# A change to a kernel

A Trainium2 kernel in raw Bass. Each change is traced through the code before it is run; then its result is given, and at the end why.

## The inputs

From the reference program:

~~~python
kernel_name = 'mk_gnn_ffn_d4_gnn_r8_e359c9'
~~~

The reference program's inputs, by name, type and shape:

~~~text
x: float32 [1250, 1024]
src: int32 [20000]
dst: int32 [20000]
edge_type_8: int32 [20000]
edge_weight: float32 [20000]
L0_gnn_rms_w: float32 [1024]
L0_gnn_W_down: float32 [1024, 256]
L0_gnn_Wl: float32 [256, 256]
L0_gnn_Wr: float32 [256, 256]
L0_gnn_att: float32 [4, 64]
L0_gnn_W_up: float32 [256, 1024]
L0_ffn_W_in: float32 [1024, 512]
L0_ffn_b_in: float32 [512]
L0_ffn_W_out: float32 [512, 1024]
L0_ffn_b_out: float32 [1024]
L1_gnn_weight: float32 [8, 1024, 1024]
L1_gnn_root: float32 [1024, 1024]
L1_gnn_bias: float32 [1024]
L1_gnn_w_gate: float32 [2048, 1024]
L1_gnn_b_gate: float32 [1024]
L1_ffn_ternary_weight: int32 [1024, 1024]
L1_ffn_bias: float32 [1024]
L1_ffn_act_scale: float32 []
L2_gnn_W: float32 [1024, 1024]
L2_gnn_a: float32 [1, 2048]
L2_ffn_clip_x: float32 [1]
L2_ffn_clip_down: float32 [1]
L2_ffn_w_gate: float32 [352, 1024]
L2_ffn_w_up: float32 [352, 1024]
L2_ffn_w_down: float32 [1024, 352]
L3_gnn_wenc: float32 [500, 1024]
L3_gnn_benc: float32 [500]
L3_gnn_wdec: float32 [1024, 500]
L3_gnn_bdec: float32 [1024]
L3_gnn_conv_weight: float32 [500, 500]
L3_gnn_lin_weight: float32 [500, 500]
L3_ffn_w1: float32 [8, 1024, 512]
L3_ffn_b1: float32 [8, 512]
L3_ffn_w2: float32 [8, 512, 1024]
L3_ffn_b2: float32 [8, 1024]
L3_ffn_wr: float32 [1024, 8]
L3_ffn_br: float32 [8]
~~~

## The kernel

This version passes the check below. Parts that the changes do not touch are left out, as marked.

~~~python
from contextlib import ExitStack
import concourse.bass as bass
from concourse import mybir
F32 = mybir.dt.float32
BF16 = mybir.dt.bfloat16
F32R = mybir.dt.float32r
I32 = mybir.dt.int32
ALU = mybir.AluOpType
ACT = mybir.ActivationFunctionType
AX = mybir.AxisListType
RMAX = bass.bass_isa.ReduceOp.max
N = 1250
R = 125
T = N // R
D = 1024
KC = D // 128
E = 20000
EP = E // R
SLOT = 128
LANES = 8
NT = -(-((E + T * (SLOT - 1)) // SLOT) // LANES) * LANES
# ... lines 22 to 28 left out
SRC, DST, YROW, CROW, LOC, WGT, TYP, REC = 0, 1, 2, 3, 4, 5, 6, 8
def semaphore(nc, st, name, pool_dma=False):
    s = nc.alloc_semaphore(name)
    def give_back():
        if pool_dma:
            nc.gpsimd.dma_reset(range(s.num, s.num + 1))
        nc.gpsimd.sem_clear(s)
        nc.release_semaphore(s)
    st.callback(give_back)
    return s
def lanes(nc, st, name, n=2, pool_dma=False):
    return [semaphore(nc, st, f"{name}{u}", pool_dma) for u in range(n)]
def steps(eng, n, body, after=0):
    first = isinstance(after, int) and after == 0
    if first:
        body(0)
    with eng.Fori(1 if first else 0, n) as i:
        body(i)
def unless_first(eng, sem, value):
    if not (isinstance(value, int) and value == 0):
        eng.wait_ge(sem, value)
def make_constants(nc, K, edge_inputs):
    with ExitStack() as st:
        sem = lambda n: semaphore(nc, st, n)
# ... lines 53 to 76 left out
def sort_edges(nc, K, key, pay, tile_node, table, name, beside=None):
    with ExitStack() as st:
        sb = lambda n, s, d=F32: st.enter_context(nc.sbuf_tensor(f"{name}_{n}", s, d))
        sem = lambda n: semaphore(nc, st, f"{name}_{n}")
        key_f = sb("key_f", [R, EP])
        group = sb("group", [R, EP])
# ... lines 83 to 210 left out
        def body(i):
            for u in range(LANES):
                unless_first(pool, self.lane_sent[u], i * 16)
                pool.tensor_copy(self.lane[:, u, :], self.pay[:, ds(i * LANES + u, 1), :].rearrange("p a c -> p (a c)")
                                 ).then_inc(self.lane_full[u], 1)
                pool.wait_ge(self.lane_full[u], i + 1)
                pool.sem_inc(self.sending, 1)
                pool.indirect_dma_start(self.table[:, :],
                                        bass.IndirectOffsetOnAxis(ap=self.lane[:, u, REC:REC + 1], axis=0),
                                        self.lane[:, u, 0:REC], None).then_inc(self.lane_sent[u], 16)
# ... lines 221 to 230 left out
def products_of_halves(pe, out, lefts, rights, start=True, stop=True):
    todo = [(a, b) for left, right in zip(lefts, rights)
            for a, b in ((left[0], right[0]), (left[0], right[1]), (left[1], right[0]))]
    for n, (a, b) in enumerate(todo):
        last = pe.matmul(out, a, b, start=start and n == 0, stop=stop and n == len(todo) - 1)
    return last
# ... lines 237 to 251 left out
    dh, dl, qh, ql, rest, part = temps
# ... lines 253 to 275 left out
    high, low, rest, part = temps
# ... lines 277 to 296 left out
    q, high, rest = work[:, 0, :], work[:, 1, :], work[:, 2, :]
# ... lines 298 to 307 left out
    for half, part in ((sd_high, high), (sd_high, out), (sd_low, high), (sd_low, out)):
# ... lines 309 to 312 left out
def normalize(nc, K, XT, name, rms=None, prefetch=(), magnitude=None, precise=False, table=None,
              beside=None):
    with ExitStack() as st:
        sb = lambda n, s, d=F32: st.enter_context(nc.sbuf_tensor(f"{name}_{n}", s, d))
        sem = lambda n: semaphore(nc, st, f"{name}_{n}")
# ... lines 318 to 323 left out
        temps, top, most = sb("temps", [R, 6, T]), sb("top", [R, 2, T]), sb("most", [128, 1])
# ... lines 325 to 332 left out
        rows_full, turned, emptied, stored = (lanes(nc, st, f"{name}_{n}")
                                              for n in ("rows_full", "turned", "emptied", "stored"))
# ... lines 335 to 447 left out
                def step(i):
                    for u in range(2):
                        unless_first(pe, emptied[u], i)
                        pe.wait_ge(rows_full[u], i + 1)
                        for k in range(KC):
                            last = pe.transpose(ps[u][:, k // 4, (k % 4) * R:(k % 4 + 1) * R],
                                                rows[:, u, 128 * k:128 * (k + 1)], K.ident[0:R, 0:R])
                        last.then_inc(turned[u], 1)
# ... lines 456 to 480 left out
        sb = lambda n, s, d=F32: st.enter_context(nc.sbuf_tensor(f"{name}_{n}", s, d))
# ... lines 482 to 487 left out
        fetched = lanes(nc, st, f"{name}_fetched")
        left_full, multiplied, consumed, stored = (lanes(nc, st, f"{name}_{n}")
                                                   for n in ("left_full", "multiplied", "consumed", "stored"))
# ... lines 491 to 497 left out
                def step(i):
                    for u in range(2):
                        unless_first(act, multiplied[u], i)
                        for n, a in enumerate(lhs):
                            last = act.activation(left[n][:, u, :, :], a[:, :, ds((i * 2 + u) * R, R)], ACT.Copy)
                        last.then_inc(left_full[u], 1)
# ... lines 504 to 508 left out
                def step(i):
                    for u in range(2):
                        unless_first(pe, consumed[u], i)
                        pe.wait_ge(left_full[u], i + 1)
                        for b in range(banks):
                            cols = slice(512 * b, min(width, 512 * (b + 1)))
                            todo = [(n, k) for n, a in enumerate(lhs) for k in range(a.shape[1])]
                            for n, k in todo:
                                last = pe.matmul(ps[u][:, cols], left[n][:, u, k, :], weights[n][:, k, cols],
                                                 start=(n, k) == todo[0], stop=(n, k) == todo[-1])
                        last.then_inc(multiplied[u], 1)
# ... lines 520 to 522 left out
                def step(i):
                    for u in range(2):
                        dve.drain()
                        if tables:
                            unless_first(dve, stored[u], i * (16 * len(tables)))
                        if fetch is not None:
                            dve.wait_ge(fetched[u], (i + 1) * 16)
                        dve.wait_ge(multiplied[u], i + 1)
                        consume(dve, i * 2 + u, u, ps[u], out, rows_in).then_inc(consumed[u], 1)
# ... lines 532 to 554 left out
def columns_product(nc, name, XTs, weights, chunk, n_chunks, finish, loaded=(), prefetch=(), cols=COLS,
                    beside=None, then=None):
    with ExitStack() as st:
        sem = lambda n: semaphore(nc, st, f"{name}_{n}")
        ps = [st.enter_context(nc.psum_tensor(f"{name}_ps{u}", [128, 512], F32)) for u in range(4)]
        multiplied, finished = sem("multiplied"), sem("finished")
# ... lines 561 to 593 left out
def turn_matrices(nc, K, name, jobs, loaded=()):
    with ExitStack() as st:
        sem = lambda n: semaphore(nc, st, f"{name}_{n}")
# ... lines 597 to 621 left out
def edge_pass(nc, K, name, records, tile_node, gathers, prepare, build, products, absorb, width,
              middle=None, setup=None, pairs=False):
    with ExitStack() as st:
        sem = lambda n: semaphore(nc, st, f"{name}_{n}")
# ... lines 626 to 629 left out
        fetching, indexed = sem("fetching"), lanes(nc, st, f"{name}_indexed", LANES)
        gathered = lanes(nc, st, f"{name}_gathered", LANES, pool_dma=True)
        prepared, middled, built, multiplied = (lanes(nc, st, f"{name}_{n}", LANES) for n in
                                                ("prepared", "middled", "built", "multiplied"))
        absorbed = lanes(nc, st, f"{name}_absorbed")
        STEPS = NT // LANES
        with nc.Block() as block:
            @block.gpsimd
            def _(pool):
                def step(i):
# ... lines 640 to 651 left out
            def _(dve):
# ... lines 653 to 671 left out
                def take(i, u, b):
                    dve.drain()
                    dve.wait_ge(multiplied[u], i + 1)
                    absorb(dve, b, ps[u % 2]).then_inc(absorbed[u % 2], 1)
                def body(i, last):
# ... lines 677 to 704 left out
            def _(pe):
                def step(i):
                    for u in range(LANES):
                        unless_first(pe, absorbed[u % 2], i * (LANES // 2) + u // 2)
                        lead = u - u % 2 if pairs else u
                        pe.wait_ge(built[lead] if build is not None else middled[u], i + 1)
                        pe.wait_ge(gathered[u], (i + 1) * (16 * n_cols))
                        products(pe, u, ps[u % 2]).then_inc(multiplied[u], 1)
                steps(pe, STEPS, step)
def turn_rows(nc, K, name, produce, cp, chunks, dst):
    with ExitStack() as st:
        rows = st.enter_context(nc.sbuf_tensor(f"{name}_rows", [R, 2, cp * chunks], F32))
        ps = [st.enter_context(nc.psum_tensor(f"{name}_ps{u}", [128, 2, 512], F32)) for u in range(2)]
        rows_full, turned, emptied = (lanes(nc, st, f"{name}_{n}") for n in ("rows_full", "turned", "emptied"))
        with nc.Block() as block:
            @block.vector
            def _(dve):
                def step(i):
                    for u in range(2):
                        unless_first(dve, turned[u], i)
                        produce(dve, i * 2 + u, rows[:, u, :]).then_inc(rows_full[u], 1)
                steps(dve, T // 2, step)
            @block.tensor
            def _(pe):
                def step(i):
                    for u in range(2):
                        unless_first(pe, emptied[u], i)
                        pe.wait_ge(rows_full[u], i + 1)
                        for k in range(chunks):
                            last = pe.transpose(ps[u][0:cp, k // 4, (k % 4) * R:(k % 4 + 1) * R],
                                                rows[:, u, cp * k:cp * (k + 1)], K.ident[0:R, 0:R])
                        last.then_inc(turned[u], 1)
# ... lines 737 to 748 left out
def largest(nc, K, name, src, out):
    with ExitStack() as st:
        part = st.enter_context(nc.sbuf_tensor(f"{name}_part", [128, 1], F32))
# ... lines 752 to 764 left out
def quantize(nc, K, name, src, scale, whole, low=None, limits=None):
# ... lines 766 to 790 left out
def on_vector(nc, body, name="v"):
# ... lines 792 to 838 left out
def attention_layer(nc, K, I):
    HID, H = 256, 4
    HD = HID // H
    with ExitStack() as st:
        sb = lambda n, s, d=F32: st.enter_context(nc.sbuf_tensor(f"l0_{n}", s, d))
        sem = lambda n: semaphore(nc, st, f"l0_{n}")
# ... lines 845 to 855 left out
        with ExitStack() as s2:
            XT = s2.enter_context(nc.sbuf_tensor("l0_XT", [128, KC, N], F32))
            hT = s2.enter_context(nc.sbuf_tensor("l0_hT", [128, 2, N], F32))
# ... lines 859 to 862 left out
            part = lambda n: lambda pool: send.run(pool, cuts[n], cuts[n + 1])
# ... lines 864 to 878 left out
        with ExitStack() as s2:
# ... lines 880 to 884 left out
            top = sb2("top", [R, H])
# ... lines 886 to 923 left out
        with ExitStack() as s2:
            sb2 = lambda n, s, d=F32: s2.enter_context(nc.sbuf_tensor(f"l0w_{n}", s, d))
# ... lines 926 to 936 left out
        with ExitStack() as s2:
            sb2 = lambda n, s, d=F32: s2.enter_context(nc.sbuf_tensor(f"l0b_{n}", s, d))
# ... lines 939 to 1037 left out
def spread_to_edges(nc, K, name, records, tile_node, values, dst):
    w = dst.shape[2]
    STEPS = NT // (2 * PACK)
    with ExitStack() as st:
# ... lines 1042 to 1045 left out
        hot, turned, ready, multiplied, kept = (lanes(nc, st, f"{name}_{n}")
                                                for n in ("hot", "turned", "ready", "multiplied", "kept"))
        with nc.Block() as block:
# ... lines 1049 to 1068 left out
            def _(pe):
                def turn(i, v):
# ... lines 1071 to 1075 left out
                def multiply(i, v):
# ... lines 1077 to 1084 left out
                    last.then_inc(multiplied[v], 1)
# ... lines 1086 to 1098 left out
            def _(act):
                def step(i):
                    for v in range(2):
                        unless_first(act, multiplied[v], i)
                        act.wait_ge(turned[v], i + 1)
                        act.activation(turned_hot[:, v, :], ps_turn[v][:, :], ACT.Copy).then_inc(ready[v], 1)
                steps(act, STEPS, step)
def quantized_ffn(nc, K, I):
    F = 512
    with ExitStack() as st:
        sb = lambda n, s, d=F32: st.enter_context(nc.sbuf_tensor(f"f0_{n}", s, d))
        weights_in = semaphore(nc, st, "f0_weights_in")
# ... lines 1111 to 1116 left out
        hT = sb("hT", [128, 4, N])
        temps = sb("temps", [128, 6, 4])
        wide_temps = hT[:, :, :].rearrange("p c n -> p (c n)")
        def scale_16(amax, scale, back):
            def body(dve):
                dve.tensor_scalar(amax[:, :], amax[:, :], 1e-8, None, ALU.max)
                dve.drain()
                divide(dve, 32767.0, amax[:, :], scale[:, :], [temps[:, n, 0:1] for n in range(6)])
                dve.tensor_scalar(amax[:, :], amax[:, :], back, None, ALU.mult)
            return body
        with ExitStack() as s2:
            sb2 = lambda n, s, d=F32: s2.enter_context(nc.sbuf_tensor(f"f0_{n}", s, d))
            XT = sb2("XT", [128, KC, N])
            w_in = sb2("w_in", [128, KC, F])
            part, inverse = sb2("part", [128, F]), sb2("inverse", [128, F])
# ... lines 1132 to 1136 left out
            reduced, shared, quantized = (semaphore(nc, s2, f"f0_{n}") for n in ("reduced", "shared", "quantized"))
            with nc.psum_tensor("f0_ps", [128, 512], F32) as ps, nc.Block() as block:
                @block.vector
                def _(dve):
# ... lines 1141 to 1146 left out
                    dve.nop().then_inc(quantized, 1)
# ... lines 1148 to 1156 left out
                def _(pool):
                    pool.wait_ge(reduced, 1)
                    pool.partition_all_reduce(col_max[:, :], part[:, :], 128, RMAX).then_inc(shared, 1)
# ... lines 1160 to 1166 left out
            high, low = sb2("high", [128, KC, N], BF16), sb2("low", [128, KC, N], BF16)
# ... lines 1168 to 1194 left out
def relational_layer(nc, K, I):
    M = NR + 2
    with ExitStack() as st:
        Y = K.scratch("Y", [M * N, D])
        inv_edge = st.enter_context(nc.sbuf_tensor("l1_inv_edge", [SLOT, NT, 1], F32))
        with ExitStack() as s2:
# ... lines 1201 to 1206 left out
            w_in, w_used = lanes(nc, s2, "l1_w_in"), lanes(nc, s2, "l1_w_used")
            walking = semaphore(nc, s2, "l1_walking")
# ... lines 1209 to 1213 left out
            high_full, left_full, multiplied, copied, stored, w_split = (
                lanes(nc, s2, f"l1_{n}") for n in ("high_full", "left_full", "multiplied", "copied", "stored", "w_split"))
            H = T // 2
# ... lines 1217 to 1221 left out
            c_fetching = semaphore(nc, s2, "l1_c_fetching")
            with nc.Block() as block:
# ... lines 1224 to 1248 left out
                def _(sp):
                    def store(r, v):
                        with sp.Fori(0, H) as i:
                            for u in range(2):
                                sp.wait_ge(copied[u], before(r, v, i) + 1)
                                sp.wait_ge(K.edges_in, 64)
                                sp.dma_start(Y[ds(r * N + (i * 2 + u) * R, R), v * HD:(v + 1) * HD], out[:, u, :]
                                             ).then_inc(stored[u], 16)
                    def load(r, v, src, next_v):
                        sp.wait_ge(w_split[v], r + 1)
                        sp.wait_ge(K.edges_in, 64)
                        sp.dma_start(w[:, :, :], src[:, :, next_v * HD:(next_v + 1) * HD]).then_inc(w_in[next_v], 16)
# ... lines 1261 to 1274 left out
                    for u in range(2):
                        sp.wait_ge(stored[u], 16 * M * 2 * H)
                @block.scalar
                def _(act):
                    def high(i, u):
                        act.activation(left_high[:, u, :, :], XT[:, :, ds((i * 2 + u) * R, R)], ACT.Copy
                                       ).then_inc(high_full[u], 1)
                    def matrix(r):
                        for v in range(2):
                            def step(i, following):
                                for u in range(2):
                                    unless_first(act, stored[u], before(r, v, i) * 16)
                                    act.wait_ge(multiplied[u], before(r, v, i) + 1)
                                    act.activation(out[:, u, :], ps[u][:, :], ACT.Copy).then_inc(copied[u], 1)
                                    high(following, u)
                            first = isinstance(r, int) and v == 0
# ... lines 1291 to 1299 left out
                def _(pe):
                    def matrix(r):
                        for v in range(2):
                            pe.wait_ge(w_split[v], r + 1)
                            pe.sem_inc(walking, 1)
                            def step(i):
                                for u in range(2):
                                    unless_first(pe, copied[u], before(r, v, i))
                                    pe.wait_ge(left_full[u], before(r, v, i) + 1)
                                    products_of_halves(pe, ps[u][:, :],
                                                       [(left_high[:, u, k, :], left_low[:, u, k, :]) for k in range(KC)],
                                                       [(w_high[:, v, k, :], w_low[:, v, k, :]) for k in range(KC)]
                                                       ).then_inc(multiplied[u], 1)
                            steps(pe, H, step, after=r * 2 + v)
                            pe.nop().then_inc(w_used[v], 1)
                    steps(pe, M, matrix)
                @block.vector
                def _(dve):
                    def split_w(v, chunks):
# ... lines 1319 to 1321 left out
                        for c in chunks:
                            last = dve.tensor_tensor(w_low[:, v, c, :], w[:, c, :], w_high[:, v, c, :].bitcast(F32),
                                                     ALU.subtract)
                        return last
                    def low(r, v, i, u):
                        dve.wait_ge(high_full[u], before(r, v, i) + 1)
                        dve.tensor_tensor(left_low[:, u, :, :], XT[:, :, ds((i * 2 + u) * R, R)],
                                          left_high[:, u, :, :].bitcast(F32), ALU.subtract).then_inc(left_full[u], 1)
                    def matrix(r, last_matrix):
                        for v in range(2):
# ... lines 1332 to 1334 left out
                            for i in (H - 2, H - 1):
                                for u in range(2):
# ... lines 1337 to 1339 left out
                                    if i == H - 2 and u == 0:
                                        dve.wait_ge(w_in[1 - v], (r + v + 1) * 16)
# ... lines 1342 to 1346 left out
                    dve.wait_ge(w_in[0], 16)
# ... lines 1348 to 1353 left out
        bias = st.enter_context(nc.sbuf_tensor("l1_bias", [R, D], F32))
        b_gate = st.enter_context(nc.sbuf_tensor("l1_b_gate", [R, D], F32))
        w_gate = st.enter_context(nc.sbuf_tensor("l1_w_gate", [128, KC, D], F32))
        gate_in = semaphore(nc, st, "l1_gate_in")
# ... lines 1358 to 1398 left out
def ternary_ffn(nc, K, I):
    with ExitStack() as st:
        sb = lambda n, s, d=F32: st.enter_context(nc.sbuf_tensor(f"f1_{n}", s, d))
        weights_in = semaphore(nc, st, "f1_weights_in")
        wT = sb("wT", [128, KC, D], BF16)
        bias = sb("bias", [R, D])
        scale, inverse = sb("scale", [128, 1]), sb("inverse", [128, 1])
        q = sb("q", [128, KC, N], BF16)
        with ExitStack() as s2:
            sb2 = lambda n, s, d=F32: s2.enter_context(nc.sbuf_tensor(f"f1_{n}", s, d))
# ... lines 1409 to 1415 left out
            def body(dve):
                dve.wait_ge(weights_in, 48)
                dve.tensor_scalar(scale[:, :], scale[:, :], 1e-5, None, ALU.max)
                dve.tensor_scalar(w_b[:, :, :], w_i[:, :, :], -1.0, None, ALU.add)
                dve.drain()
                dve.reciprocal(inverse[:, :], scale[:, :])
# ... lines 1422 to 1430 left out
def graph_attention_layer(nc, K, I):
    with ExitStack() as st:
        sb = lambda n, s, d=F32: st.enter_context(nc.sbuf_tensor(f"l2_{n}", s, d))
        weights_in = semaphore(nc, st, "l2_weights_in")
        W = D + 2
        HR, AL = K.scratch("HR", [N, W]), K.scratch("AL", [N, 1])
        with ExitStack() as s2:
            sb2 = lambda n, s, d=F32: s2.enter_context(nc.sbuf_tensor(f"l2_{n}", s, d))
# ... lines 1439 to 1456 left out
        with ExitStack() as s2:
            sb2 = lambda n, s, d=F32: s2.enter_context(nc.sbuf_tensor(f"l2_{n}", s, d))
# ... lines 1459 to 1481 left out
        low = sb("low", [R, T, D])
# ... lines 1483 to 1499 left out
def gated_ffn(nc, K, I):
    F, FP = 352, 88
    FC = F // FP
    with ExitStack() as st:
        sb = lambda n, s, d=F32: st.enter_context(nc.sbuf_tensor(f"f2_{n}", s, d))
        weights_in = semaphore(nc, st, "f2_weights_in")
# ... lines 1506 to 1514 left out
        with ExitStack() as s2:
            sb2 = lambda n, s, d=F32: s2.enter_context(nc.sbuf_tensor(f"f2_{n}", s, d))
# ... lines 1517 to 1524 left out
            def body(dve):
                for w, q, m, p in ((w_g, q_g, m_g, FP), (w_u, q_u, m_u, FP), (w_d, q_d, m_d, 128)):
                    n = w.shape[1]
                    quantize_rows(dve, w[:, :, :], m[:, :], w[:, :, :], inv[0:p, 0:n])
                    dve.tensor_copy(q[:, :, :], w[:, :, :])
                    dve.tensor_scalar(m[:, :], m[:, :], 1.0 / 127, None, ALU.mult)
                    dve.drain()
# ... lines 1532 to 1538 left out
        def scale_8(amax, clip, inverse):
            def body(dve):
                dve.tensor_scalar(amax[:, :], amax[:, :], clip, 1.0 / 127, ALU.mult, ALU.mult)
                dve.drain()
                dve.reciprocal(inverse, amax[:, :])
            return body
        with ExitStack() as s2:
            sb2 = lambda n, s, d=F32: s2.enter_context(nc.sbuf_tensor(f"f2_{n}", s, d))
# ... lines 1547 to 1571 left out
def convolution_layer(nc, K, I):
    M, MP, MC = 500, 125, 4
    with ExitStack() as st:
        sb = lambda n, s, d=F32: st.enter_context(nc.sbuf_tensor(f"l3_{n}", s, d))
# ... lines 1576 to 1581 left out
        with ExitStack() as s2:
            sb2 = lambda n, s, d=F32: s2.enter_context(nc.sbuf_tensor(f"l3_{n}", s, d))
            hT = sb2("hT", [MP, MC, N])
            with ExitStack() as s3:
# ... lines 1586 to 1588 left out
                weights_in = semaphore(nc, s3, "l3_weights_in")
# ... lines 1590 to 1607 left out
                columns_product(nc, "l3_enc", [XT[:, :, :]], [w_encT[:, :, :]], MP, MC,
                                lambda act, m, c0, c1, p: act.activation(hT[:, m, c0:c1], p, ACT.Sigmoid,
                                                                         bias=b_enc[:, m:m + 1]))
# ... lines 1611 to 1637 left out
def expert_ffn(nc, K, I):
    NE, F, FC = 8, 512, 4
    ROWS = 2 * R
    GROUPS = -(-((N + NE * (ROWS - 1)) // ROWS) // 2) * 2
    S = 2 * GROUPS
    with ExitStack() as st:
        sb = lambda n, s, d=F32: st.enter_context(nc.sbuf_tensor(f"f3_{n}", s, d))
# ... lines 1645 to 1649 left out
        ids = sb("ids", [R, S], I32)
        expert = sb("expert", [1, GROUPS], I32)
        with ExitStack() as s2:
            sb2 = lambda n, s, d=F32: s2.enter_context(nc.sbuf_tensor(f"f3_{n}", s, d))
# ... lines 1654 to 1656 left out
            weights_in = semaphore(nc, s2, "f3_weights_in")
# ... lines 1658 to 1661 left out
            logit, first, one = sb2("logit", [R, T, NE]), sb2("first", [R, T, NE]), sb2("one", [R, T])
# ... lines 1663 to 1666 left out
            def choose(dve):
                dve.tensor_reduce(one[:, :], logit[:, :, :], AX.X, ALU.max)
                dve.drain()
                dve.tensor_tensor(logit[:, :, :], logit[:, :, :], wide(one[:, :]), ALU.subtract)
                dve.drain()
                dve.tensor_scalar(gate[:, :, :], logit[:, :, :], 0.0, None, ALU.is_equal)
                dve.memset(one[:, :], 0.0)
                dve.drain()
                for e in range(NE):
                    here = first[:, :, e:e + 1].rearrange("p t a -> p (t a)")
                    mark = gate[:, :, e:e + 1].rearrange("p t a -> p (t a)")
                    dve.tensor_tensor(here, mark, one[:, :], ALU.is_gt)
                    dve.drain()
                    dve.tensor_tensor(one[:, :], one[:, :], here, ALU.max)
                    dve.drain()
                dve.scalar_tensor_tensor(out=logit[:, :, :], in0=first[:, :, :], scalar=-FAR, in1=logit[:, :, :],
# ... lines 1683 to 1687 left out
            at, node = sb2("at", [R, T, NE]), sb2("node", [R, T], I32)
            node_f, place_f = sb2("node_f", [R, T]), sb2("place_f", [R, T])
            group_f, blank = sb2("group_f", [1, GROUPS]), sb2("blank", [1, S * R], I32)
            ps = s2.enter_context(nc.psum_tensor("f3_ps", [128, 2, 512], F32))
            exp_done, ranked, blank_set, blank_in, numbered, placed = (
                semaphore(nc, s2, f"f3_{n}") for n in ("exp_done", "ranked", "blank_set", "blank_in", "numbered", "placed"))
            sent, ids_in = lanes(nc, s2, "f3_sent", T, pool_dma=True), semaphore(nc, s2, "f3_ids_in")
            with nc.Block() as block:
# ... lines 1696 to 1699 left out
                def _(pe):
                    marks = first[:, :, :].rearrange("p t e -> p (t e)")
                    pe.matmul(ps[0:R, 0, 0:T * NE], K.upper[0:R, 0:R], marks, start=True, stop=True)
                    pe.matmul(ps[:, 1, 0:T * NE], K.ones[0:R, :], marks, start=True, stop=True).then_inc(ranked, 1)
                @block.vector
                def _(dve):
# ... lines 1706 to 1720 left out
                    dve.tensor_scalar(counted[:, 0, :], counted[:, 0, :], ROUND, None, ALU.subtract)
# ... lines 1722 to 1724 left out
                    dve.tensor_tensor(counted[:, 2, :], counted[:, 1, :], counted[:, 0, :], ALU.subtract)
# ... lines 1726 to 1731 left out
                    dve.tensor_tensor(at[:, :, :], at[:, :, :], first[:, :, :], ALU.mult)
# ... lines 1733 to 1754 left out
                def _(sp):
# ... lines 1756 to 1760 left out
                    with nc.allow_non_contiguous_dma(reason="one number per row"):
                        sp.dma_start(ids[:, :], order.rearrange("(s p) a -> p (s a)", p=R)).then_inc(ids_in, 16)
                    sp.wait_ge(ids_in, 16)
        experts(nc, K, I, S, normed, ids, expert, results)
        BACK = 5
        with ExitStack() as s2:
            index = s2.enter_context(nc.sbuf_tensor("f3_back_index", [R, BACK, 1], I32))
            rows = s2.enter_context(nc.sbuf_tensor("f3_back_rows", [R, BACK, D], F32))
            indexed, added = lanes(nc, s2, "f3_back_indexed", BACK), lanes(nc, s2, "f3_added", BACK)
            written = lanes(nc, s2, "f3_written", BACK)
            fetched = lanes(nc, s2, "f3_back_fetched", BACK, pool_dma=True)
            fetching = semaphore(nc, s2, "f3_back_fetching")
            with nc.Block() as block:
                @block.gpsimd
                def _(pool):
                    def step(i):
                        for u in range(BACK):
                            unless_first(pool, added[u], i)
                            pool.tensor_copy(index[:, u, :], place[:, ds(i * BACK + u, 1)]).then_inc(indexed[u], 1)
                            pool.wait_ge(indexed[u], i + 1)
                            pool.sem_inc(fetching, 1)
                            pool.indirect_dma_start(rows[:, u, :], None, results,
                                                    bass.IndirectOffsetOnAxis(ap=index[:, u, :], axis=0)
                                                    ).then_inc(fetched[u], 16)
                    steps(pool, T // BACK, step)
                @block.vector
                def _(dve):
                    with dve.Fori(0, T // BACK) as i:
                        for u in range(BACK):
                            x = flat(K.X[:, ds(i * BACK + u, 1), :])
                            dve.wait_ge(fetched[u], (i + 1) * 16)
                            dve.scalar_tensor_tensor(out=x, in0=rows[:, u, :], scalar=share[:, ds(i * BACK + u, 1)], in1=x,
                                                     op0=ALU.mult, op1=ALU.add).then_inc(added[u], 1)
                @block.sync
                def _(sp):
                    with sp.Fori(0, T // BACK) as i:
                        for u in range(BACK):
                            sp.wait_ge(added[u], i + 1)
                            sp.dma_start(K.out[ds((i * BACK + u) * R, R), :], flat(K.X[:, ds(i * BACK + u, 1), :])
                                         ).then_inc(written[u], 16)
                    for u in range(BACK):
                        sp.wait_ge(written[u], 16 * (T // BACK))
# ... lines 1803 to 1826 stand in the diff
                def step(i):
                    for u in range(QUADS):
                        unless_first(pool, turned[u], i)
                        pool.tensor_copy(index[:, u, :], ids[:, ds(i * QUADS + u, 1)]).then_inc(indexed[u], 1)
                        pool.wait_ge(indexed[u], i + 1)
                        pool.sem_inc(fetching, 1)
                        pool.indirect_dma_start(rows[:, u, :], None, normed,
                                                bass.IndirectOffsetOnAxis(ap=index[:, u, :], axis=0)
                                                ).then_inc(fetched[u], 16)
# ... lines 1836 to 1943 stand in the diff
    ctx = ExitStack()
    with ctx:
        sb = lambda n, s, d=F32: ctx.enter_context(nc.sbuf_tensor(n, s, d))
        sem = lambda n: semaphore(nc, ctx, n)
        K = Shared()
        K.scratch = lambda n, s, d=F32: nc.dram_tensor(n, s, d, kind="Internal").ap()
        K.x_dram, K.out = I["x"], out
        K.act_scale = I["L1_ffn_act_scale"]
        K.X = sb("X", [R, T, D])
        K.mean, K.rstd = sb("mean", [R, T]), sb("rstd", [R, T])
# ... lines 1954 to 1965 stand in the diff
        with ExitStack() as st:
            sb2 = lambda n, s, d=F32: st.enter_context(nc.sbuf_tensor(n, s, d))
            K.src, K.dst, K.etype = (sb2(n, [R, EP], I32) for n in ("src", "dst", "etype"))
            K.weight = sb2("weight", [R, EP])
            by_part = lambda a: a.rearrange("(p e) -> p e", p=R)
            make_constants(nc, K, [(K.src[:, :], by_part(I["src"])), (K.dst[:, :], by_part(I["dst"])),
                                   (K.etype[:, :], by_part(I["edge_type_8"])), (K.weight[:, :], by_part(I["edge_weight"]))])
            on_vector(nc, lambda dve: dve.memset(K.round[:, :], ROUND))
            sort_edges(nc, K, K.dst[:, :], K.pay_dst, K.dst_tile, K.dst_table, "sort_dst")
            sort_edges(nc, K, K.src[:, :], K.pay_src, K.src_tile, K.src_table, "sort_src",
                       beside=lambda pool: K.send_dst.run(pool, 0, 3))
        layers = [attention_layer, quantized_ffn, relational_layer, ternary_ffn, graph_attention_layer, gated_ffn,
# ... lines 1978 to 1984 stand in the diff
        'L1_ffn_act_scale', 'L2_gnn_W', 'L2_gnn_a', 'L2_ffn_clip_x', 'L2_ffn_clip_down', 'L2_ffn_w_gate',
        'L2_ffn_w_up', 'L2_ffn_w_down', 'L3_gnn_wenc', 'L3_gnn_benc', 'L3_gnn_wdec', 'L3_gnn_bdec',
        'L3_gnn_conv_weight', 'L3_gnn_lin_weight', 'L3_ffn_w1', 'L3_ffn_b1', 'L3_ffn_w2', 'L3_ffn_b2', 'L3_ffn_wr',
        'L3_ffn_br']
def kernel(**inputs):
    import numpy as _np
    import concourse.bacc as _bacc
    from concourse import mybir as _mybir
    from concourse.bass_utils import run_bass_kernel_spmd as _run
    nc = _bacc.Bacc("TRN2", target_bir_lowering=False, num_devices=1)
    arrays, aps = {}, {}
    for name in _INS:
# ... lines 1997 to 2000 left out
        aps[name] = nc.dram_tensor(f"in_{name}_dram", a.shape, _mybir.dt.from_np(a.dtype), kind="ExternalInput").ap()
# ... lines 2002 to 2005 left out
~~~

## The check

Each version is built for the chip and then run in the instruction-level simulator with its race detector on. The run must end, and the outputs must be finite and agree with the reference within bounds. A version can fail by a data race, a semaphore race, a deadlock, NaN or inf, wrong values, a read of memory that it has not written, or a refusal by the build. The simulator fills memory that was never written with NaN and refuses most reads of bytes that still belong to an earlier tile.

## Change 1, to the kernel above

~~~diff
--- before.py
+++ after.py
@@ -1803,24 +1803,38 @@
 def experts(nc, K, I, S, normed, ids, expert, results):
     F, FC = 512, 4
     QUADS = 4
+    STEPS = S // QUADS
     with ExitStack() as st:
         sb = lambda n, s, d=F32: st.enter_context(nc.sbuf_tensor(f"f3_{n}", s, d))
-        w1, w2 = sb("w1", [128, 2, KC, F]), sb("w2", [128, 2, FC, D])
+        sem = lambda n: semaphore(nc, st, f"f3_{n}")
+        w1, w2 = sb("w1", [128, KC, F]), sb("w2", [128, FC, D])
+        w1_high, w1_low = sb("w1_high", [128, KC, F], F32R), sb("w1_low", [128, KC, F], F32R)
+        w2_high, w2_low = sb("w2_high", [128, FC, D], F32R), sb("w2_low", [128, FC, D], F32R)
         b1, b2 = sb("b1", [128, 2, FC]), sb("b2", [R, 2, D])
         index, rows = sb("index", [R, QUADS, 1], I32), sb("rows", [R, QUADS, D])
-        xT, hT = sb("xT", [128, 2, KC, 2 * R]), sb("hT", [128, 2, FC, 2 * R])
+        x_high, x_low = sb("x_high", [128, KC, 2 * R], F32R), sb("x_low", [128, KC, 2 * R], F32R)
+        hT = sb("hT", [128, FC, 2 * R])
+        h_high, h_low = sb("h_high", [128, FC, 2 * R], F32R), sb("h_low", [128, FC, 2 * R], F32R)
         y = sb("y", [R, 2, D])
         turn = st.enter_context(nc.psum_tensor("f3_turn", [128, 2, 512], F32))
         upper = st.enter_context(nc.psum_tensor("f3_up", [128, 2, 512], F32))
         lower = [st.enter_context(nc.psum_tensor(f"f3_down{u}", [R, D], F32)) for u in range(2)]
-        w1_in, w2_in, w_used = (lanes(nc, st, f"f3_{n}") for n in ("w1_in", "w2_in", "w_used"))
+        w1_in, w2_in = lanes(nc, st, "f3_w1_in"), lanes(nc, st, "f3_w2_in")
         indexed, turned = (lanes(nc, st, f"f3_{n}", QUADS) for n in ("indexed", "turned"))
-        fetched, fetching = lanes(nc, st, "f3_fetched", QUADS, pool_dma=True), semaphore(nc, st, "f3_fetching")
-        emptied, up_done, gelu_done, x_full = (semaphore(nc, st, f"f3_{n}") for n in
-                                               ("emptied", "up_done", "gelu_done", "x_full"))
-        h_used, multiplied, consumed, stored = (lanes(nc, st, f"f3_{n}") for n in
-                                                ("h_used", "multiplied", "consumed", "stored"))
-        STEPS = S // QUADS
+        fetched, fetching = lanes(nc, st, "f3_fetched", QUADS, pool_dma=True), sem("fetching")
+        x_top, x_full, up_done, h_top, h_full = (sem(n) for n in ("x_top", "x_full", "up_done", "h_top", "h_full"))
+        w1_top, w2_top, w1_split, w2_split, w1_used, w2_used = (
+            sem(n) for n in ("w1_top", "w2_top", "w1_split", "w2_split", "w1_used", "w2_used"))
+        multiplied, consumed, stored = (lanes(nc, st, f"f3_{n}") for n in ("multiplied", "consumed", "stored"))
+        def groups(eng, first, body):
+            first()
+            for v in range(2):
+                body(0, v, False)
+            with eng.Fori(1, STEPS - 1) as i:
+                for v in range(2):
+                    body(i, v, False)
+            for v in range(2):
+                body(STEPS - 1, v, v == 1)
         with nc.Block() as block:
             @block.gpsimd
             def _(pool):
@@ -1836,108 +1850,131 @@
                 steps(pool, STEPS, step)
             @block.sync
             def _(sp):
-                def load(group, v):
+                def load(group, v, split_before):
                     e = sp.value_load(expert[0:1, ds(group, 1)], min_val=0, max_val=7)
                     one = lambda a: a[ds(e, 1)]
                     with nc.allow_non_contiguous_dma(reason="a column of biases per chunk"):
-                        sp.dma_start(w1[:, v, :, :], one(I["L3_ffn_w1"]).rearrange("a (c p) n -> p (a c) n", p=128)).then_inc(w1_in[v], 16)
+                        unless_first(sp, w1_split, split_before)
+                        sp.dma_start(w1[:, :, :], one(I["L3_ffn_w1"]).rearrange("a (c p) n -> p (a c) n", p=128)).then_inc(w1_in[v], 16)
                         sp.dma_start(b1[:, v, :], one(I["L3_ffn_b1"]).rearrange("a (c p) -> p (a c)", p=128)).then_inc(w1_in[v], 16)
-                        sp.dma_start(w2[:, v, :, :], one(I["L3_ffn_w2"]).rearrange("a (c p) n -> p (a c) n", p=128)).then_inc(w2_in[v], 16)
+                        unless_first(sp, w2_split, split_before)
+                        sp.dma_start(w2[:, :, :], one(I["L3_ffn_w2"]).rearrange("a (c p) n -> p (a c) n", p=128)).then_inc(w2_in[v], 16)
                         sp.dma_start(b2[:, v, :], one(I["L3_ffn_b2"]).broadcast_to([R, D])).then_inc(w2_in[v], 16)
-                def store(i, v):
+                def body(i, v, last_group):
+                    if not last_group:
+                        load(i * 2 + v + 1, 1 - v, i * 2 + v + 1)
                     for h in range(2):
                         sp.wait_ge(consumed[h], i * 2 + (v + 1))
                         sp.nop()
                         sp.dma_start(results[ds((i * 4 + v * 2 + h) * R, R), :], y[:, h, :]).then_inc(stored[h], 16)
-                for v in range(2):
-                    load(v, v)
-                with sp.Fori(0, STEPS - 1) as i:
-                    for v in range(2):
-                        store(i, v)
-                        sp.wait_ge(w_used[v], i + 1)
-                        load(i * 2 + 2 + v, v)
-                for v in range(2):
-                    store(STEPS - 1, v)
+                groups(sp, lambda: load(0, 0, 0), body)
                 for h in range(2):
                     sp.wait_ge(stored[h], 16 * 2 * STEPS)
             @block.tensor
             def _(pe):
                 def transposes(i, v):
                     for h in range(2):
-                        unless_first(pe, emptied, i * 4 + (2 * v + h))
+                        unless_first(pe, x_full, i * 4 + (2 * v + h))
                         pe.wait_ge(fetched[2 * v + h], (i + 1) * 16)
                         for k in range(KC):
                             last = pe.transpose(turn[:, k // 4, (k % 4) * R:(k % 4 + 1) * R],
                                                 rows[:, 2 * v + h, 128 * k:128 * (k + 1)], K.ident[0:R, 0:R])
                         last.then_inc(turned[2 * v + h], 1)
-                def group(i, v, last_group):
-                    pe.wait_ge(w1_in[v], (i + 1) * 32)
+                def body(i, v, last_group):
+                    pe.wait_ge(w1_split, i * 2 + (v + 1))
                     pe.wait_ge(x_full, i * 4 + (2 * v + 2))
                     for m in range(FC):
-                        for k in range(KC):
-                            last = pe.matmul(upper[:, m // 2, (m % 2) * 256:(m % 2) * 256 + 2 * R],
-                                             w1[:, v, k, 128 * m:128 * (m + 1)], xT[:, v, k, :],
-                                             start=(k == 0), stop=(k == KC - 1))
+                        last = products_of_halves(
+                            pe, upper[:, m // 2, (m % 2) * 256:(m % 2) * 256 + 2 * R],
+                            [(w1_high[:, k, 128 * m:128 * (m + 1)], w1_low[:, k, 128 * m:128 * (m + 1)]) for k in range(KC)],
+                            [(x_high[:, k, :], x_low[:, k, :]) for k in range(KC)])
                         if m % 2:
                             last.then_inc(up_done, 1)
+                    pe.nop().then_inc(w1_used, 1)
                     if not last_group:
                         transposes(i + v, 1 - v)
-                    pe.wait_ge(w2_in[v], (i + 1) * 32)
-                    pe.wait_ge(gelu_done, i * 8 + (4 * v + 4))
+                    pe.wait_ge(w2_split, i * 2 + (v + 1))
+                    pe.wait_ge(h_full, i * 2 + (v + 1))
                     for h in range(2):
                         unless_first(pe, consumed[h], i * 2 + v)
                         for b in range(2):
-                            for k in range(FC):
-                                last = pe.matmul(lower[h][:, 512 * b:512 * (b + 1)], hT[:, v, k, h * R:(h + 1) * R],
-                                                 w2[:, v, k, 512 * b:512 * (b + 1)], start=(k == 0), stop=(k == FC - 1))
+                            cols = slice(512 * b, 512 * (b + 1))
+                            last = products_of_halves(
+                                pe, lower[h][:, cols],
+                                [(h_high[:, k, h * R:(h + 1) * R], h_low[:, k, h * R:(h + 1) * R]) for k in range(FC)],
+                                [(w2_high[:, k, cols], w2_low[:, k, cols]) for k in range(FC)])
                         last.then_inc(multiplied[h], 1)
-                    pe.nop().then_inc(h_used[v], 1)
-                transposes(0, 0)
-                for v in range(2):
-                    group(0, v, False)
-                with pe.Fori(1, STEPS - 1) as i:
-                    for v in range(2):
-                        group(i, v, False)
-                for v in range(2):
-                    group(STEPS - 1, v, v == 1)
+                    pe.nop().then_inc(w2_used, 1)
+                groups(pe, lambda: transposes(0, 0), body)
             @block.scalar
             def _(act):
                 def take(i, v):
                     for h in range(2):
                         act.wait_ge(turned[2 * v + h], i + 1)
                         for q in range(2):
-                            last = act.activation(xT[:, v, 4 * q:4 * q + 4, h * R:(h + 1) * R],
+                            last = act.activation(x_high[:, 4 * q:4 * q + 4, h * R:(h + 1) * R],
                                                   turn[:, q, 0:4 * R].rearrange("p (c r) -> p c r", c=4), ACT.Copy)
-                        last.then_inc(emptied, 1)
-                        act.drain()
-                        act.nop().then_inc(x_full, 1)
-                def group(i, v, last_group):
-                    unless_first(act, h_used[v], i)
+                        last.then_inc(x_top, 1)
+                def take_w(i, v, w, high, w_in, top, used):
+                    act.wait_ge(w_in[v], (i + 1) * 32)
+                    unless_first(act, used, i * 2 + v)
+                    n = w.shape[1] // 2
+                    for q in range(2):
+                        act.activation(high[:, q * n:(q + 1) * n, :], w[:, q * n:(q + 1) * n, :], ACT.Copy).then_inc(top, 1)
+                def first():
+                    take_w(0, 0, w1, w1_high, w1_in, w1_top, w1_used)
+                    take(0, 0)
+                    take_w(0, 0, w2, w2_high, w2_in, w2_top, w2_used)
+                def body(i, v, last_group):
+                    unless_first(act, h_full, i * 2 + v)
                     for m in range(FC):
                         act.wait_ge(up_done, i * 4 + (2 * v + m // 2 + 1))
-                        act.activation(hT[:, v, m, :], upper[:, m // 2, (m % 2) * 256:(m % 2) * 256 + 2 * R], ACT.Gelu,
-                                       bias=b1[:, v, m:m + 1]).then_inc(gelu_done, 1)
+                        act.activation(hT[:, m, :], upper[:, m // 2, (m % 2) * 256:(m % 2) * 256 + 2 * R], ACT.Gelu,
+                                       bias=b1[:, v, m:m + 1])
+                    act.drain()
+                    unless_first(act, w2_used, i * 2 + v)
+                    act.activation(h_high[:, :, :], hT[:, :, :], ACT.Copy).then_inc(h_top, 1)
                     if not last_group:
                         take(i + v, 1 - v)
-                take(0, 0)
-                for v in range(2):
-                    group(0, v, False)
-                with act.Fori(1, STEPS - 1) as i:
-                    for v in range(2):
-                        group(i, v, False)
-                for v in range(2):
-                    group(STEPS - 1, v, v == 1)
+                        take_w(i + v, 1 - v, w1, w1_high, w1_in, w1_top, w1_used)
+                        take_w(i + v, 1 - v, w2, w2_high, w2_in, w2_top, w2_used)
+                groups(act, first, body)
             @block.vector
             def _(dve):
-                def step(i):
-                    for v in range(2):
-                        for h in range(2):
-                            unless_first(dve, stored[h], (i * 2 + v) * 16)
-                            dve.wait_ge(multiplied[h], i * 2 + (v + 1))
-                            dve.tensor_tensor(y[:, h, :], lower[h][:, :], b2[:, v, :], ALU.add).then_inc(consumed[h], 1)
-                        dve.drain()
-                        dve.nop().then_inc(w_used[v], 1)
-                steps(dve, STEPS, step)
+                def x_halves(i, v):
+                    for h in range(2):
+                        dve.wait_ge(x_top, i * 4 + (2 * v + h + 1))
+                        for q in range(2):
+                            part = slice(4 * q, 4 * q + 4), slice(h * R, (h + 1) * R)
+                            last = dve.tensor_tensor(x_low[:, part[0], part[1]],
+                                                     turn[:, q, 0:4 * R].rearrange("p (c r) -> p c r", c=4),
+                                                     x_high[:, part[0], part[1]].bitcast(F32), ALU.subtract)
+                        last.then_inc(x_full, 1)
+                def w_halves(i, v, w, high, low, top, split):
+                    n = w.shape[1] // 2
+                    for q in range(2):
+                        part = slice(q * n, (q + 1) * n)
+                        dve.wait_ge(top, i * 4 + (2 * v + q + 1))
+                        last = dve.tensor_tensor(low[:, part, :], w[:, part, :], high[:, part, :].bitcast(F32), ALU.subtract)
+                    last.then_inc(split, 1)
+                def first():
+                    w_halves(0, 0, w1, w1_high, w1_low, w1_top, w1_split)
+                    x_halves(0, 0)
+                    w_halves(0, 0, w2, w2_high, w2_low, w2_top, w2_split)
+                def body(i, v, last_group):
+                    dve.wait_ge(h_top, i * 2 + (v + 1))
+                    dve.tensor_tensor(h_low[:, :, :], hT[:, :, :], h_high[:, :, :].bitcast(F32), ALU.subtract).then_inc(h_full, 1)
+                    if not last_group:
+                        x_halves(i + v, 1 - v)
+                        w_halves(i + v, 1 - v, w1, w1_high, w1_low, w1_top, w1_split)
+                    for h in range(2):
+                        unless_first(dve, stored[h], (i * 2 + v) * 16)
+                        dve.wait_ge(multiplied[h], i * 2 + (v + 1))
+                        dve.tensor_tensor(y[:, h, :], lower[h][:, :], b2[:, v, :], ALU.add).then_inc(consumed[h], 1)
+                    dve.drain()
+                    if not last_group:
+                        w_halves(i + v, 1 - v, w2, w2_high, w2_low, w2_top, w2_split)
+                groups(dve, first, body)
 class Shared:
     pass
 def gnn_ffn_stack(nc, I, out):
@@ -1954,12 +1991,13 @@
         K.ones, K.ident, K.upper = sb("ones", [128, 128]), sb("ident", [128, 128]), sb("upper", [128, 128])
         K.identb, K.ident4b = sb("identb", [128, 128], BF16), sb("ident4b", [128, 4, 128], BF16)
         K.count, K.round = sb("count", [128, NT]), sb("round", [128, 1])
-        K.by_dst, K.by_src = sb("by_dst", [SLOT, NT, REC], I32), sb("by_src", [SLOT, NT, REC], I32)
+        K.by_dst = sb("by_dst", [SLOT, NT, REC], I32)
         K.dst_tile, K.src_tile = sb("dst_tile", [1, NT // PACK], I32), sb("src_tile", [1, NT // PACK], I32)
         K.edges_in, K.x_in = sem("edges_in"), sem("x_in")
         K.inv_count = K.scratch("inv_count", [N * NR, 1])
-        K.pay_src = sb("pay_src", [R, EP, REC + 1], I32)
-        until_sent = ctx.enter_context(ExitStack())
+        until_attended, until_related, until_sent = (ctx.enter_context(ExitStack()) for _ in range(3))
+        K.by_src = until_attended.enter_context(nc.sbuf_tensor("by_src", [SLOT, NT, REC], I32))
+        K.pay_src = until_related.enter_context(nc.sbuf_tensor("pay_src", [R, EP, REC + 1], I32))
         K.pay_dst = until_sent.enter_context(nc.sbuf_tensor("pay_dst", [R, EP, REC + 1], I32))
         K.dst_table, K.src_table = (K.scratch(f"{n}_table", [SLOT * NT, REC], I32) for n in ("dst", "src"))
         K.send_dst = Sending(nc, until_sent, K.pay_dst, K.dst_table, K.by_dst, "send_dst")
@@ -1978,7 +2016,10 @@
                   convolution_layer, expert_ffn]
         for layer in layers:
             layer(nc, K, I)
-            until_sent.close()
+            for last_user, buffers in ((attention_layer, until_sent), (relational_layer, until_related),
+                                       (graph_attention_layer, until_attended)):
+                if layer is last_user:
+                    buffers.close()
 _INS = ['x', 'src', 'dst', 'edge_type_8', 'edge_weight', 'L0_gnn_rms_w', 'L0_gnn_W_down', 'L0_gnn_Wl', 'L0_gnn_Wr',
         'L0_gnn_att', 'L0_gnn_W_up', 'L0_ffn_W_in', 'L0_ffn_b_in', 'L0_ffn_W_out', 'L0_ffn_b_out', 'L1_gnn_weight',
         'L1_gnn_root', 'L1_gnn_bias', 'L1_gnn_w_gate', 'L1_gnn_b_gate', 'L1_ffn_ternary_weight', 'L1_ffn_bias',
~~~

### Trace

1. The hunks, in order.
- `experts` set-up: `w1`, `w2`, `xT`, `hT` lose their double buffers; F32R pairs `w1_high/low`, `w2_high/low`, `x_high/low`, `h_high/low` appear. Semaphores `x_top`, `x_full`, `h_top`, `h_full`, `w*_top`, `w*_split`, `w*_used` replace `emptied`, `gelu_done`, `w_used`, `h_used`. `groups` holds the common loop.
- SP: loads one group ahead behind the split counts.
- PE: three products per pair of halves; two `pe.nop()` increments.
- ACT: rounds x, w1, w2 and h into the high parts.
- DVE: subtracts to form the low parts, then adds the bias.
- `gnn_ffn_stack`: `by_src` and `pay_src` move to earlier-closing stacks, with closes per layer.

2. Sizes. GROUPS: (1250 + 8*249)/250 rounds up to 13, then to 14. S = 28 and STEPS = 7. `groups` gives trips 0, then 1 to 5, then 6, with v = 0, 1: 14 groups g = 2i+v. The next group is `(i + v, 1 - v)`: after (0,0) comes (0,1), after (0,1) comes (1,0), after (6,0) comes (6,1). Only (6,1) skips its successor. The counts are right.

3. Is there room? Bytes per partition in `experts`:
- w1 and w2: 16384 each; their four parts: 65536.
- x parts 16000, hT 4000, h parts 8000, rows 16384.
- b2 8192, y 8192, b1 and index 48.

That makes 159120. Printed globals: X 40960, mean and rstd 80, the three matrices 1536, identities 1280, count and round 676, `by_dst` 168*8*4 = 5376, or 49908. Together 209028, plus the tile lists and the outer f3 buffers. The Trainium skill's SBUF page gives about 208 KiB = 212992 usable, so about 3.9 KB remains. `ids` takes 112 and `expert` 56; left-out lines 1645 to 1649 hold the rest, and the tile lists depend on a left-out PACK. Keeping `by_src` (5376) and `pay_src` (5760) would overflow, so the closes are needed. The sum appears to fit, narrowly. PSUM stays at 2+2+4 = 8 banks.

4. Are the stacks closed in allocation order? The stacks hold `by_src`, then `pay_src`, then `pay_dst`. They close as sent, related, attended: last in, first out. Whether convolution still reads `by_src` lies in left-out lines; nothing printed contradicts the closes.

5. Operands. `act.activation(x_high..., turn..., ACT.Copy)` produces F32R from fp32, and DVE subtracts `x_high[...].bitcast(F32)`: one PSUM input and one SBUF input. Relational already writes `left_high` with ACT Copy and feeds such pairs to `products_of_halves`. Upper output is 250 columns at 0 or 256; lower is 512 columns in one bank. Groups sharing an upper bank run one after the other, so `start` for m = 1 destroys no open sum. This closes.

6. The turn banks. PE's half n waits `x_full` >= n; ACT waits `turned` and increments `x_top`; DVE waits `x_top` >= n+1, reads and increments `x_full`. First trip: transposes h=0 unguarded, ACT, DVE, x_full=1, then h=1. Middle, g = 5: halves 10 and 11 wait 10 and 11. ACT and DVE alternate on the bank, so no collision.

7. May x be overwritten while upper reads it? ACT reaches `take` for g+1 only after `up_done` >= 2g+2, which the last upper matmul increments. PE could start only after `x_full` 2g+2, so DVE's reads are finished too. Upper of g+1 waits `x_full` 2g+4, which follows ACT's gelus of g through `x_top`. Both upper banks are therefore free.

8. hT and h. Before gelus ACT waits `h_full` >= g, so DVE has read the old hT and h_high. `act.drain()` separates the gelus from the copy that reads hT. DVE writes h_low after `h_top` g+1; ACT had by then seen `up_done` of g, and PE's matmuls complete in program order, so lower of g-1 has finished. Closes.

9. SP loads. For g+1 it waits `w1_split` >= g+1: ACT and DVE have read w1 of g. b1 of parity 1-v was last read by gelus of g-1, before ACT's `take_w` of g. The w2 load waits `w2_split` >= g+1, which DVE gives after the add of g-1, freeing b2. `w1_in` gets two increments of 16 per load and is awaited at (i+1)*32, the full total. The next load on that lane lies behind a split that follows that wait. Closes.

10. Deadlock? At g, DVE waits `x_top` and `w1_top` of g+1 before `multiplied`. ACT's w1 copy needs load g+1, which SP issues after store g-1, and `w1_used` g+1, which PE gives before its transposes. ACT's w2 copy needs `w2_used` g+1, after lower of g, which needs `w2_split` g+1 from DVE's previous body and `h_full`. DVE's w2 split is last in its body. First trip: SP `load(1, 1, 1)` waits only for DVE's `first`. Last trip: no load, and final store counts are 16*14. No cycle.

11. w1_used: `pe.nop().then_inc(w1_used, 1)`. The skill's PSUM page warns that a trailing nop's increment may precede completion. Here ACT has also waited on the last upper matmul's `up_done`, so w1_high is covered without the nop; w1_low follows `w1_top`.

12. w2_used: ACT overwrites w2_high for g+1 after `unless_first(act, used, i * 2 + v)`, that is w2_used >= g+1, raised by `pe.nop()` after lower of g. Does another wait cover it? `turned` of g+1 precedes lower in PE order, and ACT never waits `multiplied`. DVE does before w2_low, which is safe. So w2_high rests on the nop alone, undrained. By the skill's PSUM page that is unsafe on silicon: ACT could replace rows the last matmuls still read. The old `h_used` nop was backed by `up_done`, so it offers no evidence. Whether the simulator raises a PE nop's increment before earlier matmuls finish is not shown by any printed line; an in-order model closes this.

13. y and lower. DVE waits `stored[h]` >= 16g and `multiplied[h]` >= g+1; PE waits `consumed[h]` >= g. Closes.

14. Weighing. Counts, buffers, deadlock and operands close; space is tight yet fits the printed sums. The riskiest access is ACT's write of w2_high, closed only by `pe.nop().then_inc(w2_used, 1)`. If the checker follows the warning in step 12, a data race comes first. If PE's instructions retire in order for it, the version passes. A pass is forecast by a small margin.

Verdict before the run: it passes the check (chance of passing: 60 in 100).

### Result

The version failed with a data race.

~~~text
RaceCondition: Single-core race (core 0)
WRITE(f3_w2_high) without proper synchronization with prior op READ(f3_w2_high) which is PE instruction #9301, but this WRITE is only synchronized with PE instructions through #9274.
Prior Instruction I-16702 :  PE Matmult out=[dt.float32@f3_down1_set:[[1024, 125], [1, 512]]] in=[dt.float32r@f3_w2_high_set:[[4096, 128], [1, 512]], dt.float32r@f3_h_low_set+125:[[1000, 128], [1, 125]]] start_tensor_calc=False stop_tensor_calc=False tile_size=(128, 128) tile_position=(0, 0) 
Current Instruction I-17634 : ACT Activation wait:S[f3_w2_used]>=1 out=[dt.float32r@f3_w2_high_set:[[4096, 128], [1, 2048]]] in=[dt.float32@f3_w2_set:[[4096, 128], [1, 2048]], 0, 1, 0] func=ActivationFunctionType.Copy  update:S[f3_w2_top]++1
~~~

## Trying a fix

Step 12 found it. ACT I-17634, waiting only for `f3_w2_used>=1`, overwrites `f3_w2_high` while PE #9301 (I-16702, lower half `f3_down1`) may still read it. The `pe.nop()` vouches for nothing beyond #9274. `multiplied[1]` rides on each group's last lower matmul.

~~~diff
--- before.py
+++ after.py
@@ -1824,6 +1824,6 @@
         fetched, fetching = lanes(nc, st, "f3_fetched", QUADS, pool_dma=True), sem("fetching")
         x_top, x_full, up_done, h_top, h_full = (sem(n) for n in ("x_top", "x_full", "up_done", "h_top", "h_full"))
-        w1_top, w2_top, w1_split, w2_split, w1_used, w2_used = (
-            sem(n) for n in ("w1_top", "w2_top", "w1_split", "w2_split", "w1_used", "w2_used"))
+        w1_top, w2_top, w1_split, w2_split, w1_used = (
+            sem(n) for n in ("w1_top", "w2_top", "w1_split", "w2_split", "w1_used"))
         multiplied, consumed, stored = (lanes(nc, st, f"f3_{n}") for n in ("multiplied", "consumed", "stored"))
         def groups(eng, first, body):
@@ -1905,5 +1905,4 @@
                                 [(w2_high[:, k, cols], w2_low[:, k, cols]) for k in range(FC)])
                         last.then_inc(multiplied[h], 1)
-                    pe.nop().then_inc(w2_used, 1)
                 groups(pe, lambda: transposes(0, 0), body)
             @block.scalar
@@ -1925,5 +1924,5 @@
                     take_w(0, 0, w1, w1_high, w1_in, w1_top, w1_used)
                     take(0, 0)
-                    take_w(0, 0, w2, w2_high, w2_in, w2_top, w2_used)
+                    take_w(0, 0, w2, w2_high, w2_in, w2_top, multiplied[1])
                 def body(i, v, last_group):
                     unless_first(act, h_full, i * 2 + v)
@@ -1933,10 +1932,10 @@
                                        bias=b1[:, v, m:m + 1])
                     act.drain()
-                    unless_first(act, w2_used, i * 2 + v)
+                    unless_first(act, multiplied[1], i * 2 + v)
                     act.activation(h_high[:, :, :], hT[:, :, :], ACT.Copy).then_inc(h_top, 1)
                     if not last_group:
                         take(i + v, 1 - v)
                         take_w(i + v, 1 - v, w1, w1_high, w1_in, w1_top, w1_used)
-                        take_w(i + v, 1 - v, w2, w2_high, w2_in, w2_top, w2_used)
+                        take_w(i + v, 1 - v, w2, w2_high, w2_in, w2_top, multiplied[1])
                 groups(act, first, body)
             @block.vector
~~~

`multiplied[1]` rises once per group, as `w2_used` did, so every count stays. It rises on the last matmul of half 1, after all reads of w2_high and h_high. No wait moves, so no cycle appears, and one semaphore fewer is taken. The `w1_used` nop stays because `up_done` already covers w1_high. What remains is a second fault hidden by the first, in the values or in a later buffer; the recount of the other buffers found none. Chance of passing: 85 in 100.

The patched version passed the check.

The run confirms the patched version in the check; it was not run on a chip. The patch cures the fault: the count that frees `w2_high` and `h_high` now rises when the last lower matmul completes. No wait is added or moved and nothing of the change is given up. The `w1_used` nop has the same form. Since `up_done` backs it, it is redundant rather than a second fault.

## Why change 1 failed

The Trainium skill's PSUM page gives the deciding rule: the sequencer waits only for earlier instructions to be dispatched, so a trailing nop's increment is not a completion signal. Before the change, `w2` was refilled only behind `w_used`, which DVE raised after waiting for `multiplied`, itself attached to matmuls.

On a chip, by the same page, ACT may replace weights that matmuls still read (not run).

The trace in hindsight. Step 12 found the exact pair and cited the right rule, then ended with "an in-order model closes this", and step 14 forecast a pass on that. It assumed without support that the check might order PE's nop behind earlier matmuls. The page states the contrary for a nop, and no printed line offers another ordering: ACT's last other waits on PE before this write are `turned` and `w1_used`, both raised before the lower matmuls of that group in PE order. That was enough to forecast the race.

Step 2 also miscounts, without effect on the verdict: `(N + NE * (ROWS - 1)) // ROWS` floors 3242/250 to 12, so `GROUPS` is 12, S is 24, STEPS is 6 and the last group is (5,1). Step 10's final store count is therefore 16*12, its "Last trip: no load" holds only for the v = 1 group of that trip, and in step 3 `ids` takes 96 bytes and `expert` 48. The step 3 sum of 209028 bytes stands.

Step 11 is right that `up_done` covers `w1_high`. Step 8 is right that `up_done` of g, coming after lower of g-1 in PE order, covers `h_low`. It covers ACT's write of `h_high` too, although the patched version moves that write's wait to `multiplied[1]` as well. Step 12 is also right that the earlier kernel's `h_used` nop was backed by `up_done`.

To carry over. When a change frees a buffer through an increment on a nop, look for other ordering: a wait, made by the overwriting engine or passed on to it through another engine, on an increment attached to the last instruction that reads the buffer or to a later compute instruction of the same engine, or a drain of that engine that the increment rides on or follows. With neither, treat the overwrite as a race.
